# A change to a kernel

A Trainium2 kernel in Tile for eight cores. Each change is traced through the code before it is run; then its result is given, and at the end why.

## The inputs

From the reference program:

~~~python
kernel_name = 'mk_sandwich_d1_jaxref_r8_140a74'
~~~

The reference program's inputs, by name, type and shape, before any split over the cores:

~~~text
L0_attn_x: bfloat16 [2, 1024, 128]
L0_attn_wq: bfloat16 [128, 1024]
L0_attn_wk_down: bfloat16 [128, 64]
L0_attn_wv_down: bfloat16 [128, 64]
L0_attn_wk_up: bfloat16 [32, 128]
L0_attn_wv_up: bfloat16 [32, 128]
L0_attn_wo: bfloat16 [1024, 128]
L0_ffn_gate_weight: bfloat16 [32, 128]
L0_ffn_gate_bias: bfloat16 [32]
L0_ffn_w_gate: bfloat16 [32, 128, 64]
L0_ffn_w_up: bfloat16 [32, 128, 64]
L0_ffn_w_down: bfloat16 [32, 64, 128]
L0_ffn_shared_w_gate: bfloat16 [128, 64]
L0_ffn_shared_w_up: bfloat16 [128, 64]
L0_ffn_shared_w_down: bfloat16 [64, 128]
L0_ffn_anchor_w_gate: bfloat16 [16, 128, 32]
L0_ffn_anchor_w_up: bfloat16 [16, 128, 32]
L0_ffn_anchor_w_down: bfloat16 [16, 32, 128]
~~~

## The kernel

This version passes the check below. Parts that the changes do not touch are left out, as marked.

~~~python
from concourse import mybir
A = mybir.AluOpType
F = mybir.ActivationFunctionType
ENG = mybir.EngineType
BF = mybir.dt.bfloat16
F32 = mybir.dt.float32
I32 = mybir.dt.int32
U32 = mybir.dt.uint32
BIG = 3.0e38
LO, HI = 1.0e-25, 1.0e25
EPS = 1e-5
FILL = 0.6
SWITCH = 109
LNSET = "natural_log_exp_and_others"
SILUSET = "silu_and_others"
HOP = {"pe": 190, "act": 150, "dve": 150, "pool": 80, "dma": 0}
SAME = {"pe": 0, "act": 145, "dve": 128, "pool": 100, "dma": 0}
WINDOW = {"pe": 60, "act": 120, "dve": 120, "pool": 500, "dma": 0}
class Plan:
    def __init__(self):
        self.ops = []
        self.writer = {}
        self.readers = {}
        self.cfg = []
    def op(self, eng, cost, fn, r=(), w=(), after=0, boost=0, cfg="full"):
        i = len(self.ops)
        self.cfg.append(cfg)
        deps = set()
        for k in r:
            if k in self.writer:
                deps.add(self.writer[k])
        for k in w:
            if k in self.writer:
                deps.add(self.writer[k])
            deps.update(self.readers.get(k, ()))
        for k in r:
            self.readers.setdefault(k, []).append(i)
        for k in w:
            self.writer[k] = i
            self.readers[k] = []
        choices = eng if isinstance(eng, dict) else {eng: cost}
        self.ops.append((choices, fn, sorted(deps), after, boost))
    def schedule(self):
        n = len(self.ops)
        users = [[] for _ in range(n)]
        for i, o in enumerate(self.ops):
            for d in o[2]:
                users[d].append(i)
        prio = [0.0] * n
        for i in reversed(range(n)):
            e = min(self.ops[i][0], key=self.ops[i][0].get)
            prio[i] = self.ops[i][0][e] + self.ops[i][4] + max([prio[u] + HOP[e] for u in users[i]], default=0)
        free = {e: 0.0 for e in HOP}
        done = {}
        left = [len(o[2]) for o in self.ops]
        ready = [i for i in range(n) if not left[i]]
        order = []
        shape = "full"
        while ready:
            cand = []
            for i in ready:
                ch, fn, deps, after, _ = self.ops[i]
                best = None
                for e, c in ch.items():
                    if e == "pe" and self.cfg[i].split(">")[0] != shape:
                        c = c + SWITCH
                    t = max([free[e], after] + [done[d][1] + (SAME[e] if done[d][0] == e else HOP[done[d][0]]) for d in deps])
                    if best is None or t + c < best[0]:
                        best = (t + c, t, e)
                cand.append((best[1], best[0], best[2], i))
            t0, _, e0, _ = min(cand)
            same = [c for c in cand if c[2] == e0 and c[0] <= t0 + WINDOW[e0]]
            t, end, e, i = max(same, key=lambda c: (prio[c[3]], -c[3]))
            free[e] = end
            if e == "pe":
                shape = self.cfg[i].split(">")[-1]
            done[i] = (e, end, t)
            order.append((t, i, e))
            ready.remove(i)
            for u in users[i]:
                left[u] -= 1
                if not left[u]:
                    ready.append(u)
        order.sort()
        return order, done
def input_shard_spec():
    return {"L0_attn_x": ("core_a", None, None)}
def kernel(tc, ins, outs):
    nc = tc.nc
    out = outs[0]
    V, S, G, T = nc.vector, nc.scalar, nc.gpsimd, nc.tensor
    p = {k.replace("L0_attn_", "").replace("L0_ffn_", ""): v for k, v in ins.items()}
    with tc.sbuf_pool(name="c", bufs=1) as cp, tc.psum_pool(name="ps", bufs=1) as pp:
        made = {}
        def ct(shape, dt, name):
            if name not in made:
                made[name] = cp.tile(shape, dt, name=name)
            return made[name]
        nbank = [0]
        def bank(b, shape, dt, name):
            nbank[0] += 1
            return pp.tile(shape, dt, name=f"{name}{nbank[0]}", offset=2048 * b)
# ... lines 103 to 113 left out
        biasb = ct([128, 32], BF, "biasb")
# ... lines 115 to 130 left out
        for t, nm in ((gw, "gate"), (uw, "up")):
            nc.sync.dma_start(out=t[:, 0:2048].rearrange("f (e i) -> f e i", e=32), in_=p["w_" + nm].rearrange("e h i -> h e i"))
        for t, nm in ((gw, "gate"), (uw, "up")):
            nc.sync.dma_start(out=t[:, 2048:2560].rearrange("f (e i) -> f e i", e=16), in_=p["anchor_w_" + nm].rearrange("e h i -> h e i"))
# ... lines 135 to 137 left out
        nc.sync.dma_start(out=wd[0:64, 20, :], in_=p["shared_w_down"][:, :])
        def chunk_cols(w_, c):
            if c < 16:
                return w_[:, 0:2048].rearrange("f (q c) -> f q c", c=16)[:, :, c]
            if c < 20:
                return w_[:, 2048:2560].rearrange("f (q c) -> f q c", c=4)[:, :, c - 16]
            return w_[:, 2560:2624]
        P = Plan()
        op = P.op
        ident = ct([128, 128], BF, "ident")
        zt = ct([128, 128], BF, "zt")
        cen = ct([128, 128], BF, "cen")
        dio = ct([128, 32], F32, "dio")
        mhalf = ct([128, 1], F32, "mhalf")
        epst = ct([128, 1], F32, "epst")
        vv = [ct([128, 4, 2, 34], BF, f"vv{h}") for h in range(2)]
        pdiag = [ct([128, 8, 128], BF, f"pdiag{d}") for d in range(4)]
        gs = [ct([128, 8], F32, f"gs{t}") for t in range(2)]
        ones = ct([128, 1], F32, "ones")
        V.memset(ones[:], 1.0)
        V.memset(zt[:], 0.0)
        V.memset(ident[:], 0.0)
        V.memset(epst[:], EPS)
        V.memset(cen[:], -1.0 / 128)
        V.memset(mhalf[:], -0.5)
        for d in range(1, 4):
            V.memset(pdiag[d][:, :, 0:32 * d], 0.0)
        G.iota(dio[:], pattern=[[-4, 32]], base=0, channel_multiplier=1, allow_small_or_imprecise_dtypes=True)
        G.affine_select(out=ident[:], in_=ident[:], compare_op=A.not_equal, fill=1.0, base=0, pattern=[[-1, 128]], channel_multiplier=1)
        G.affine_select(out=cen[:], in_=cen[:], compare_op=A.not_equal, fill=127.0 / 128, base=0, pattern=[[-1, 128]], channel_multiplier=1)
        for h in range(2):
            G.memset(vv[h][:, :, :, 32:33], 1.0)
            G.memset(gs[h][:, 4:8], -BIG)
        def load(name, t):
            op("dma", 1, lambda: None, w=[name], after=t)
        load("pid", 3650)
        load("ident", 1650)
        load("cen", 1900)
        load("x0", 2870)
        load("wq0", 3250)
        load("wq1", 3650)
        load("wku", 3950)
        load("wkd", 4250)
        load("x1", 5050)
        load("wvd", 4850)
        load("wvu", 5000)
        load("wo", 6500)
        load("gwn", 6600)
        load("biasb", 6700)
        load("gw", 14000)
        load("uw", 15000)
# ... lines 189 to 195 left out
        op("dve", 70, lambda: V.tensor_copy(jf[:], ji[:]), ["ji"], ["jf"])
        op("dve", 146, lambda: V.tensor_scalar(sel[:], dio[:], jf[:], None, A.is_equal), ["jf"], ["sel"])
        op("dve", 146, lambda: V.tensor_scalar(cap[:], dio[:], jf[:], None, A.is_le), ["jf"], ["cap"])
        op("dve", 146, lambda: V.tensor_scalar(msk[:], dio[:], jf[:], -1.0e30, A.is_gt, A.mult), ["jf"], ["msk"])
        def evac(dst, src, cost_dve, cost_act, r, w, only=None):
            ch = {"dve": cost_dve, "act": cost_act}
            if only:
                ch = {only: ch[only]}
            box = []
            def fn(e):
                (V.tensor_copy if e == "dve" else S.copy)(dst(), src())
            fn.engine = True
            op(ch, 0, fn, r, w)
        tl = {}
        def alloc(key, b, shape, dt):
            tl[key] = bank(b, shape, dt, key)
            return tl[key]
# ... lines 213 to 219 left out
        gwT = ct([128, 32], BF, "gwT")
        def mm_wqT(a):
            ps = alloc(f"wqT{a}", a, [128, 2, 128], F32)
            for h in range(2):
                T.matmul(ps[:, h, :], lhsT=wq[a // 2][:, 2 * (a % 2) + h, :], rhs=cen[:], start=True, stop=True)
# ... lines 225 to 227 left out
        def turn(key, b, src, n):
            ps = alloc(key, b, [128, n], BF)
            T.transpose(ps[:], src[:], ident[0:n, 0:n])
        op("pe", 27, lambda: turn("upk", 7, wku, 32), ["wku", "ident"], ["b7"], cfg="r32")
        evac(lambda: upk[:], lambda: tl["upk"][:], 81, 100, ["b7"], ["upk"])
        def mm_cen(key, b, src):
            ps = alloc(key, b, [128, 64], F32)
            T.matmul(ps[:], lhsT=cen[:], rhs=src[:], start=True, stop=True)
        op("pe", 60, lambda: mm_cen("wkc", 4, wkd), ["wkd", "cen"], ["b4"])
        evac(lambda: wkc[:], lambda: tl["wkc"][:], 130, 120, ["b4"], ["wkc"])
        def mm_wqk():
            ps = alloc("wqk", 7, [128, 4, 2, 32], F32)
            for h in range(8):
                T.matmul(ps[:, h % 4, h // 4, :], lhsT=wqT[h // 2][:, h % 2, :], rhs=upk[:], start=True, stop=True)
# ... lines 242 to 256 left out
        def mm_xT(h, b):
            ps = alloc(f"xT{h}", b, [128, 512], BF)
            for k in range(4):
                T.transpose(ps[:, 128 * k:128 * k + 128], (x[0] if h == 0 else xh)[:, k, :], ident[:])
        def mm_qx(h, b):
            ps = alloc(f"qx{h}", b, [128, 128], F32)
            for k in range(4):
                T.matmul(ps[:, 32 * k:32 * k + 32], lhsT=x[h][:, k, :], rhs=selr[h][:, k, :], start=True, stop=True)
        def mm_ql(h, b):
            ps = alloc(f"ql{h}", b, [128, 4, 128], F32)
            for i in range(4):
                for k in range(2):
                    T.matmul(ps[64 * k:64 * k + 64, i, :], lhsT=wqk[:, i, :], rhs=qx[h][:], start=True, stop=True, tile_position=(0, 64 * k))
        def mm_kT(h, b):
            ps = alloc(f"kT{h}", b, [128, 256], F32)
            for k in range(2):
                T.matmul(ps[64 * k:64 * k + 64, :], lhsT=wkc[:], rhs=xT[h][:, 256 * k:256 * k + 256], start=True, stop=True, tile_position=(0, 64 * k))
        def mm_v(h, b):
            ps = alloc(f"v{h}", b, [128, 4, 64], F32)
            for k in range(4):
                T.matmul(ps[:, k, :], lhsT=xT[h][:, 128 * k:128 * k + 128], rhs=wvc[:], start=True, stop=True)
        def v_scale(h):
            V.tensor_tensor(vv[h][:, :, :, 0:32], tl[f"v{h}"][:].rearrange("p k (a l) -> p k a l", a=2), rstd[h][:].unsqueeze(2).unsqueeze(3).to_broadcast([128, 4, 2, 32]), A.mult)
        def mm_xr(h, b):
            ps = alloc(f"xr{h}", b, [128, 128], F32)
            for k in range(4):
                T.matmul(ps[32 * k:32 * k + 32, :], lhsT=sel[:], rhs=x[h][:, k, :], start=True, stop=True, tile_position=(0, 32 * k))
        def aggr(h):
            for k in range(4):
                V.bn_aggr(out=mv4[h][:, k, :], in_=st4[h][:, k, :])
        xh = ct([128, 4, 128], BF, "xh")
        def x_side(h, bx, bq, bl, bk, bv):
            def turn_x():
                op("pe", 430 if h == 0 else 264, lambda: mm_xT(h, bx), [f"x{h}" if h == 0 else "xh", "ident"], [f"b{bx}"])
                evac(lambda: xT[h][:], lambda: tl[f"xT{h}"][:], 331, 478, [f"b{bx}"], [f"xT{h}"], only="dve" if h else None)
            def norm_x(k):
                op("dve", 163, lambda: V.tensor_scalar(xh[:, k, :], x[1][:, k, :], rstd[1][:, k:k + 1], None, A.mult), ["x1", "rstd1"], [f"xh{k}", "xh"])
            if h == 0:
                turn_x()
            for k in range(4):
                op("dve", 202, lambda k=k: V.bn_stats(out=st4[h][:, k, :], in_=x[h][:, k, :]), [f"x{h}"], [f"st4{h}{k}"])
            op("dve", 300, lambda: aggr(h), [f"st4{h}{k}" for k in range(4)], [f"mv4{h}"])
            op("act", 190, lambda: S.activation(lnv[h][:], mv4[h][:, :, 1], F.Ln, bias=epst[:]), [f"mv4{h}", "TAB"], [f"lnv{h}"])
            op("act", 97, lambda: S.activation(rstd[h][:], lnv[h][:], F.Exp, scale=-0.5), [f"lnv{h}", "TAB"], [f"rstd{h}"])
            op("dve", 202, lambda: V.tensor_tensor(selr[h][:], sel[:].unsqueeze(1).to_broadcast([128, 4, 32]), rstd[h][:].unsqueeze(2).to_broadcast([128, 4, 32]), A.mult), ["sel", f"rstd{h}"], [f"selr{h}"])
            op("pe", 95, lambda: mm_qx(h, bq), [f"x{h}", f"selr{h}"], [f"b{bq}"])
            evac(lambda: qx[h][:], lambda: tl[f"qx{h}"][:], 198, 158, [f"b{bq}"], [f"qx{h}"])
            op("pe", 230, lambda: mm_ql(h, bl), ["wqk", f"qx{h}"], [f"b{bl}"], cfg="c64")
            evac(lambda: qlat[h][:], lambda: tl[f"ql{h}"][:], 598, 478, [f"b{bl}"], [f"qlat{h}"], only="dve" if h else None)
            if h == 1:
                for k in range(4):
                    norm_x(k)
                turn_x()
            op("pe", 220 if h == 0 else 140, lambda: mm_kT(h, bk), ["wkc", f"xT{h}"], [f"b{bk}"], cfg="c64")
            evac(lambda: kT[h][:], lambda: tl[f"kT{h}"][:], 331, 264, [f"b{bk}"], [f"kT{h}"], only="dve" if h else None)
        def v_side(h, bv):
            op("pe", 135, lambda: mm_v(h, bv), [f"xT{h}", "wvc"], [f"b{bv}"])
            if h == 0:
                op("dve", 335, lambda: v_scale(h), [f"b{bv}", f"rstd{h}"], ["vv00", "vv01"])
            else:
                op("dve", 331, lambda: V.tensor_copy(vv[1][:, :, :, 0:32], tl["v1"][:].rearrange("p k (a l) -> p k a l", a=2)), [f"b{bv}"], ["vv10", "vv11"])
        steps = [(0, k) for k in range(4)] + [(1, k) for k in range(8)]
        pr = {}
        for t, kb in steps:
            pr[t, kb] = pdiag[kb - 4 * t] if kb >= 4 * t else ct([128, 8, 128], BF, f"pr{t}{kb}")
        def PE_MASK(t, d):
            return t == 1 and d == 3
        def dims(t, kb):
            d = kb - 4 * t
            q0 = max(0, 32 * d)
            return d, q0, 128 - q0
        def score(t, kb, b):
            d, q0, w = dims(t, kb)
            ps = alloc(f"s{t}{kb}", b, [128, 2, 512], F32)
            sv = ps[:, :, 0:4 * w].rearrange("p a (h q) -> p a h q", h=4)
            for kv in range(2):
                r = 64 * (kb % 4 // 2) + 32 * kv
                r = slice(r, r + 32)
                c = 128 * (kb % 2)
                T.matmul(sv[:, kv, :, :], lhsT=kT[kb // 4][r, c:c + 128], rhs=qlat[t][r, :, q0:128], start=True, stop=not (d >= 0 and PE_MASK(t, d)), skip_group_check=d >= 0)
            if d >= 0 and PE_MASK(t, d):
                for kv in range(2):
                    T.matmul(sv[:, kv, :, 0:32], lhsT=ident[:], rhs=msk[:].unsqueeze(1).to_broadcast([128, 4, 32]), start=False, stop=True, skip_group_check=True)
        def expo(t, kb):
            d, q0, w = dims(t, kb)
            ps = tl[f"s{t}{kb}"]
            dst = pr[t, kb][:].rearrange("p (a h) q -> p a h q", a=2)
            sc = rstd[0][:, kb:kb + 1] if kb < 4 else 1.0
            if w == 128:
                S.activation(dst.rearrange("p a h q -> p a (h q)"), ps[:], F.Exp, scale=sc)
            else:
                S.activation(dst[:, :, :, q0:128], ps[:, :, 0:4 * w].rearrange("p a (h q) -> p a h q", a=2, h=4), F.Exp, scale=sc)
        def mask(t, kb, e):
            d, q0, w = dims(t, kb)
            p_ = pr[t, kb]
            (V if e == "dve" else G).tensor_tensor(p_[:, :, q0:q0 + 32], p_[:, :, q0:q0 + 32], cap[:].unsqueeze(1).to_broadcast([128, 8, 32]), A.mult)
        def mix(t, kb):
            if kb == 0:
                alloc(f"acc{t}", 4, [128, 8, 33], F32)
            for h in range(8):
                T.matmul(tl[f"acc{t}"][:, h, :], lhsT=pr[t, kb][:, h, :], rhs=vv[kb // 4][:, kb % 4, h // 4, 0:33],
                         start=kb == 0 and h == 0, stop=kb == 4 * t + 3, skip_group_check=True)
        def attend(i):
            t, kb = steps[i]
            d, q0, w = dims(t, kb)
            b = 2 * (i % 2)
            pm = d >= 0 and PE_MASK(t, d)
            prk = f"pd{d}" if d >= 0 else f"pr{t}{kb}"
            op("pe", 2.05 * w + (240 if pm else 0), lambda: score(t, kb, b), [f"kT{kb // 4}", f"qlat{t}"] + (["msk", "ident"] if pm else []), [f"b{b}", f"b{b + 1}"], cfg="row>full" if pm else "row")
            op("act", (144 if kb < 4 else 51) + 6.67 * w, lambda: expo(t, kb), [f"b{b}", f"b{b + 1}", "rstd0", "TAB"], [prk])
            if d >= 0 and not pm:
                def fn(e):
                    mask(t, kb, e)
                fn.engine = True
                op({"pool": 625, "dve": 202}, 0, fn, [prk, "cap"], [prk])
            op("pe", 205, lambda: mix(t, kb), [prk, f"vv{kb // 4}0", f"vv{kb // 4}1"] + (["b4"] if kb else []), ["b4"])
        def stats(t, nm, src, key, bankkey, act=False):
            s6 = ct([128, 6], F32, f"s6{nm}{t}")
            mv = ct([128, 2], F32, f"mv{nm}{t}")
            ve = ct([128, 1], F32, f"ve{nm}{t}")
            r = ct([128, 1], F32, f"r{nm}{t}")
            op("dve", 200, lambda: V.bn_stats(out=s6[:], in_=src()), [bankkey], [f"s6{nm}{t}"])
            op("dve", 75, lambda: V.bn_aggr(out=mv[:], in_=s6[:]), [f"s6{nm}{t}"], [f"mv{nm}{t}"])
            if act:
                op("act", 190, lambda: S.activation(ve[:], mv[:, 1:2], F.Ln, bias=epst[:]), [f"mv{nm}{t}", "TAB3"], [f"ve{nm}{t}"])
                op("act", 97, lambda: S.activation(r[:], ve[:], F.Exp, scale=-0.5), [f"ve{nm}{t}", "TAB3"], [f"r{nm}{t}"])
                return mv, r
            op("dve", 70, lambda: V.tensor_scalar(ve[:], mv[:, 1:2], EPS, None, A.add), [f"mv{nm}{t}"], [f"ve{nm}{t}"])
            op("pool", 505, lambda: G.tensor_tensor(r[:], ve[:], mhalf[:], A.pow), [f"ve{nm}{t}"], [f"r{nm}{t}"])
            return mv, r
        xnT = [ct([128, 128], BF, f"xnT{t}") for t in range(2)]
        x1c = [ct([128, 128], F32, f"x1c{t}") for t in range(2)]
        rec = ct([128, 2, 8], F32, "rec")
        def chain(t, guarded=False):
            yn = ct([128, 8, 32], BF, f"yn{t}")
            yT = ct([128, 2, 128], BF, f"yT{t}")
            x1 = ct([128, 128], F32, f"x1{t}")
            mr = ct([128, 1], F32, f"mr{t}")
            xn = ct([128, 128], BF, f"xn{t}")
            a = f"acc{t}"
            if not guarded:
                op("dve", 115, lambda: V.reciprocal(rec[:, t, :], tl[a][:, :, 32]), ["b4"], [f"rec{t}"])
                op("dve", 335, lambda: V.tensor_tensor(yn[:], tl[a][:, :, 0:32], rec[:, t, :].unsqueeze(2).to_broadcast([128, 8, 32]), A.mult), ["b4", f"rec{t}"], [f"yn{t}"])
            def mm_yT():
                ps = alloc(f"yT{t}", 7, [128, 2, 128], BF)
                for kv in range(2):
                    T.transpose(ps[:, kv, :], yn[:, 4 * kv:4 * kv + 4, :].rearrange("q h l -> q (h l)"), ident[:])
            op("pe", 130, mm_yT, [f"yn{t}"], ["b7"])
            evac(lambda: yT[:], lambda: tl[f"yT{t}"][:], 198, 260, ["b7"], [f"yT{t}"])
            def mm_at():
                ps = alloc(f"at{t}", 7, [128, 128], F32)
                for kv in range(2):
                    T.matmul(ps[:], lhsT=yT[:, kv, :], rhs=wvo[:, kv, :], start=kv == 0, stop=kv == 1)
            op("pe", 130, mm_at, [f"yT{t}", "wvo"], ["b7"])
            mv, r = stats(t, "a", lambda: tl[f"at{t}"][:], f"at{t}", "b7")
            cov, c2, va, vb, r2 = (ct([128, 1], F32, f"{s_}{t}") for s_ in ("cov", "c2", "va", "vb", "rb"))
            junk = ct([128, 128], F32, f"junk{t}")
            op("dve", 202, lambda: V.scalar_tensor_tensor(junk[:], tl[f"at{t}"][:], 2.0 / 128, xc[t][:], A.mult, A.mult, accum_out=cov[:]), ["b7", f"xc{t}"], [f"cov{t}"])
            op("dve", 130, lambda: V.scalar_tensor_tensor(va[:], mv[:, 1:2], r[:], cov[:], A.mult, A.add), [f"mva{t}", f"ra{t}", f"cov{t}"], [f"va{t}"])
            op("dve", 130, lambda: V.scalar_tensor_tensor(vb[:], va[:], r[:], xve[t][:], A.mult, A.add), [f"va{t}", f"ra{t}", f"xve{t}"], [f"vb{t}"])
            op("pool", 505, lambda: G.tensor_tensor(r2[:], vb[:], mhalf[:], A.pow), [f"vb{t}"], [f"rb{t}"])
            op("dve", 263, lambda: V.scalar_tensor_tensor(x1[:], tl[f"at{t}"][:], r[:], xc[t][:], A.mult, A.add), ["b7", f"ra{t}", f"xc{t}"], [f"x1{t}"])
            op("dve", 70, lambda: V.tensor_tensor(mr[:], mv[:, 0:1], r[:], A.mult), [f"mva{t}", f"ra{t}"], [f"mr{t}"])
            op("dve", 256, lambda: V.tensor_scalar(xn[:], x1[:], mr[:], r2[:], A.subtract, A.mult), [f"x1{t}", f"mr{t}", f"rb{t}"], [f"xn{t}"])
            op("dve", 70, lambda: V.tensor_tensor(c2[:], xmv[t][:, 0:1], mr[:], A.subtract), [f"mr{t}", f"xmv{t}"], [f"c2{t}"])
            op("pool", 574, lambda: G.tensor_scalar(x1c[t][:], x1[:], c2[:], None, A.add), [f"x1{t}", f"c2{t}"], [f"x1c{t}"])
            def mm_xn():
                ps = alloc(f"xnT{t}", 7, [128, 128], BF)
                T.transpose(ps[:], xn[:], ident[:])
            op("pe", 70, mm_xn, [f"xn{t}"], ["b7"])
            evac(lambda: xnT[t][:], lambda: tl[f"xnT{t}"][:], 131, 158, ["b7"], [f"xnT{t}"])
        cwb = [ct([128, 2, 128], BF, f"cwb{t}") for t in range(2)]
        def route(t, rb, between=None):
            rk = f"b{rb}"
            def n(s):
                return f"{s}{t}"
            th, s2, wsel, oh = (ct([128, 32], F32, n(s)) for s in ("th", "s2", "wsel", "oh"))
            sc = ct([128, 4, 8], F32, n("sc"))
            sc2 = ct([128, 4, 8], F32, n("sc2"))
            scf = sc[:].rearrange("p a b -> p (a b)")
            scg = sc2[:].rearrange("p a b -> p (a b)")
            top = ct([128, 4, 8], F32, n("top"))
            g8, t8 = ct([128, 8], F32, n("g8")), ct([128, 8], F32, n("t8"))
            pen = ct([128, 4], F32, n("pen"))
            wsum, wsc, rw = (ct([128, 1], F32, n(s)) for s in ("wsum", "wsc", "rw"))
            cw = ct([128, 32, 4], BF, n("cw"))
            cwa = ct([128, 16, 8], BF, n("cwa"))
            lgk = n("lg")
            def mm_lg():
                ps = alloc(lgk, rb, [128, 32], F32)
                T.matmul(ps[:], lhsT=xnT[t][:], rhs=gwT[:], start=True, stop=True)
            if t == 0:
                P.last_fill = mm_lg
            op("pe", 60, mm_lg, [n("xnT"), "gwT"], [rk])
            op("act", 78, lambda: S.activation(th[:], tl[lgk][:], F.Tanh, scale=0.5), [rk, "TAB2"], [n("th")])
            op("dve", 102, lambda: V.scalar_tensor_tensor(scf, th[:], 0.5, biasb[:], A.mult, A.add), [n("th"), "biasb"], [n("sc")])
            op("pool", 177, lambda: G.tensor_scalar(s2[:], th[:], 0.5, 0.5, A.mult, A.add), [n("th")], [n("s2")])
            def tops4():
                for g in range(4):
                    V.max(out=top[:, g, :], in_=sc[:, g, :])
            op("dve", 308, tops4, [n("sc")], [n("top")])
            op("dve", 73, lambda: V.tensor_tensor(gs[t][:, 0:4], top[:, :, 0], top[:, :, 1], A.add), [n("top")], [n("gs")])
            op("dve", 77, lambda: V.max(out=g8[:], in_=gs[t][:]), [n("gs")], [n("g8")])
            op("dve", 131, lambda: V.tensor_scalar(pen[:], gs[t][:, 0:4], g8[:, 1:2], -BIG, A.is_lt, A.mult), [n("g8")], [n("pen")])
            op("dve", 102, lambda: V.tensor_tensor(sc2[:], sc[:], pen[:].unsqueeze(2).to_broadcast([128, 4, 8]), A.add), [n("pen"), n("sc")], [n("sc2")])
            op("dve", 102, lambda: V.max(out=t8[:], in_=scg), [n("sc2")], [n("t8")])
            op("dve", 163, lambda: V.scalar_tensor_tensor(wsel[:], scg, t8[:, 5:6], s2[:], A.is_ge, A.mult, accum_out=wsum[:]), [n("t8"), n("sc2"), n("s2")], [n("wsel"), n("wsum")])
            op("dve", 146, lambda: V.tensor_scalar(oh[:], scg, t8[:, 0:1], 0.1, A.is_ge, A.mult), [n("t8"), n("sc2")], [n("oh")])
            op("dve", 70, lambda: V.tensor_scalar(wsc[:], wsum[:], 1e-20, 5.0, A.add, A.mult), [n("wsum")], [n("wsc")])
            op("dve", 75, lambda: V.reciprocal(rw[:], wsc[:]), [n("wsc")], [n("rw")])
            ohp = oh[:].rearrange("p (l two) -> p l two", two=2)
            op("pool", 400, lambda: G.tensor_tensor(cwa[:], ohp[:, :, 0:1].to_broadcast([128, 16, 8]), ohp[:, :, 1:2].to_broadcast([128, 16, 8]), A.add), [n("oh")], [n("cwa")])
            op("dve", 240, lambda: V.tensor_scalar(cw[:], wsel[:].unsqueeze(2).to_broadcast([128, 32, 4]), rw[:], None, A.mult), [n("wsel"), n("rw")], [n("cw")])
            def mm_cb():
                ps = alloc(n("cb"), rb, [128, 2, 128], F32)
                T.matmul(ps[:, 0, :], lhsT=cw[:].rearrange("t e r -> t (e r)"), rhs=ident[:], start=True, stop=True)
                T.matmul(ps[:, 1, :], lhsT=cwa[:].rearrange("t e r -> t (e r)"), rhs=ident[:], start=True, stop=True)
            if between:
                between()
            op("pe", 132, mm_cb, [n("cw"), n("cwa")], [rk])
            evac(lambda: cwb[t][:], lambda: tl[n("cb")][:], 331, 264, [rk], [n("cwb")])
        def size(g):
            return (128, 4, 512) if g < 5 else (64, 1, 128)
        sg = {(t, g): ct([128, 512], BF, f"sg{t}{g}") for t in range(2) for g in range(6)}
        npair = [0]
        PAIRS = ((0, 1), (2, 3), (4, 5))
        def hidden(t, g, cast=False, cw_eng=("dve", "pool")):
            m, n, N = size(g)
            bg, bu = PAIRS[npair[0] % 3]
            npair[0] += 1
            a = sg[t, g][0:m, 0:N]
            key = f"sg{t}{g}"
            def mm(nm, b, w_):
                ps = alloc(f"{nm}{t}{g}", b, [128, 512], F32)
                for c in range(n):
                    T.matmul(ps[0:m, 128 * c:128 * c + 128], lhsT=chunk_cols(w_, 4 * g + c), rhs=xnT[t][:], start=True, stop=True)
            op("pe", 66 * n, lambda: mm("g", bg, gw), [f"xnT{t}", "gw"], [f"b{bg}"])
            op("pe", 66 * n, lambda: mm("u", bu, uw), [f"xnT{t}", "uw"], [f"b{bu}"])
            op("act", 40 + 0.86 * N, lambda: S.activation(a, tl[f"g{t}{g}"][0:m, 0:N], F.Silu), [f"b{bg}", "TAB2"], [key])
            if cast:
                u_ = ct([128, 512], BF, f"uc{t}{g}")
                op("act", 40 + 0.86 * N, lambda: S.copy(u_[0:m, 0:N], tl[f"u{t}{g}"][0:m, 0:N]), [f"b{bu}"], [f"uc{t}{g}"])
                def mul(e):
                    (V if e == "dve" else G).tensor_tensor(a, a, u_[0:m, 0:N], A.mult)
                mul.engine = True
                op({"dve": 0.52 * N + 70, "pool": 2.16 * N}, 0, mul, [key, f"uc{t}{g}"], [key])
            else:
                op("dve", 1.05 * N + 65, lambda: V.tensor_tensor(a, a, tl[f"u{t}{g}"][0:m, 0:N], A.mult), [key, f"b{bu}"], [key])
        def weigh(t, g, eng=None):
            key = f"sg{t}{g}"
            ch = {"dve": 335, "pool": 1107}
            if eng:
                ch = {eng: ch[eng]}
            def fn(e):
                a3 = sg[t, g][:].rearrange("p (c t) -> p c t", c=4)
                (V if e == "dve" else G).tensor_tensor(a3, a3, cwb[t][:, g // 4, :].unsqueeze(1).to_broadcast([128, 4, 128]), A.mult)
            fn.engine = True
            op(ch, 0, fn, [key, f"cwb{t}"], [key])
        def down(t, g, first, last, b):
            m, n, N = size(g)
            def fn():
                if first:
                    alloc(f"o{t}", b, [128, 128], F32)
                for c in range(n):
                    T.matmul(tl[f"o{t}"][:], lhsT=sg[t, g][0:m, 128 * c:128 * c + 128], rhs=wd[0:m, 4 * g + c, :],
                             start=first and c == 0, stop=last and c == n - 1)
            op("pe", 66 * n, fn, [f"sg{t}{g}", "wd"] + ([] if first else [f"b{b}"]), [f"b{b}"])
        res = [ct([128, 128], BF, f"res{t}") for t in range(2)]
        def fin(t, b, act):
            oc = ct([128, 128], F32, f"oc{t}")
            mv3, r3 = stats(t, "c", lambda: tl[f"o{t}"][:], f"o{t}", f"b{b}", act=act)
            op("dve", 256, lambda: V.tensor_scalar(oc[:], tl[f"o{t}"][:], mv3[:, 0:1], None, A.subtract), [f"b{b}", f"mvc{t}"], [f"oc{t}"])
            op("dve", 263, lambda: V.scalar_tensor_tensor(res[t][:], oc[:], r3[:], x1c[t][:], A.mult, A.add), [f"oc{t}", f"rc{t}", f"x1c{t}"], [f"res{t}"])
        x_side(0, 5, 4, 3, 2, 5)
        op("pe", 33, lambda: mm_cen("wvc", 4, wvd), ["wvd", "cen"], ["b4"])
        evac(lambda: wvc[:], lambda: tl["wvc"][:], 130, 120, ["b4"], ["wvc"])
        v_side(0, 5)
        attend(0)
        attend(1)
# ... lines 536 to 539 left out
        def residual(h):
            op("pe", 70, lambda: mm_xr(h, 5), ["sel", f"x{h}"], ["b5"], cfg="col")
            op("dve", 200, lambda: V.bn_stats(out=xs6[h][:], in_=tl[f"xr{h}"][:]), ["b5"], [f"xs6{h}"])
            op("dve", 75, lambda: V.bn_aggr(out=xmv[h][:], in_=xs6[h][:]), [f"xs6{h}"], [f"xmv{h}"])
            op("dve", 258, lambda: V.tensor_scalar(xc[h][:], tl[f"xr{h}"][:], xmv[h][:, 0:1], None, A.subtract), ["b5", f"xmv{h}"], [f"xc{h}"])
            op("dve", 70, lambda: V.tensor_scalar(xve[h][:], xmv[h][:, 1:2], EPS, None, A.add), [f"xmv{h}"], [f"xve{h}"])
        residual(0)
        op("pe", 16, lambda: turn("upv", 7, wvu, 32), ["wvu", "ident"], ["b7"], cfg="r32")
        evac(lambda: upv[:], lambda: tl["upv"][:], 81, 100, ["b7"], ["upv"], only="dve")
        def mm_wvo():
            ps = alloc("wvo", 5, [128, 2, 128], F32)
            for h in range(4):
                T.matmul(ps[32 * h:32 * h + 32, :, :], lhsT=upv[:], rhs=wo[:, h::4, :], start=True, stop=True, tile_position=(0, 32 * h))
        op("pe", 160, mm_wvo, ["upv", "wo"], ["b5"], cfg="col")
        evac(lambda: wvo[:], lambda: tl["wvo"][:], 331, 264, ["b5"], ["wvo"], only="dve")
        op("pe", 16, lambda: turn("gwT", 5, gwn, 32), ["gwn", "ident"], ["b5"], cfg="r32")
        evac(lambda: gwT[:], lambda: tl["gwT"][:], 81, 100, ["b5"], ["gwT"], only="dve")
        residual(1)
        chain(0)
        for i in range(4, 12):
            attend(i)
        op("act", 1283, lambda: S.preload_act_table_set(SILUSET), [], ["TAB", "TAB2"])
        chain(1)
        recc = ct([128, 2, 8], F32, "recc")
        okj = ct([128, 2, 8], F32, "okj")
        okc = ct([128, 1], F32, "okc")
        oki = ct([1, 1], I32, "oki")
        def mm_ok():
            ps = alloc("ok", 6, [1, 1], F32)
            T.matmul(ps[:], lhsT=okc[:], rhs=ones[:], start=True, stop=True)
        def count_ok():
            op("pool", 177, lambda: G.tensor_scalar(recc[:], rec[:], LO, HI, A.max, A.min), ["rec0", "rec1"], ["recc"])
            op("dve", 102, lambda: V.scalar_tensor_tensor(okj[:], recc[:], 1.0, rec[:], A.mult, A.is_equal, accum_out=okc[:]), ["recc", "rec0", "rec1"], ["okc"])
            op("pe", 60, mm_ok, ["okc"], ["b6"])
            op("dve", 70, lambda: V.tensor_copy(oki[:], tl["ok"][:]), ["b6"], ["oki"])
        route(0, 6, count_ok)
        CAST0 = (1, 4)
        CAST1 = (0, 1, 2, 3)
        for g in range(6):
            hidden(0, g, g in CAST0)
        for g in range(5):
            weigh(0, g)
        route(1, 7)
        for g in range(6):
            hidden(1, g, g in CAST1)
        for i, g in enumerate((5, 0, 1, 2, 3, 4)):
            down(0, g, i == 0, i == 5, 6)
        fin(0, 6, False)
        for g in range(5):
            weigh(1, g)
        for i, g in enumerate((5, 0, 1, 2, 3, 4)):
            down(1, g, i == 0, i == 5, 7)
        op("act", 1283, lambda: S.preload_act_table_set(LNSET), [], ["TAB2", "TAB3"])
        fin(1, 7, True)
        order, done = P.schedule()
        with tc.manual_schedule(engines={ENG.PE, ENG.Activation, ENG.DVE, ENG.Pool}):
            warm = bank(6, [128, 128], F32, "warm")
            def fill(n):
                for _ in range(n):
                    T.matmul(warm[:], lhsT=zt[:], rhs=zt[:], start=True, stop=True)
            fill(22)
            pe = [o for o in order if o[2] == "pe"]
            gap = {pe[k][1]: pe[k + 1][0] - done[pe[k][1]][1] for k in range(len(pe) - 1)}
            filling = True
            for t_, i, e in order:
                fn = P.ops[i][1]
                filling = filling and fn is not P.last_fill
                fn(e) if getattr(fn, "engine", False) else fn()
                if filling and gap.get(i, 0) > 150:
                    fill(int((gap[i] - 60) * (0.9 if t_ < 8000 else FILL) / 60))
        def guarded_attention(t):
            K = 512 * (t + 1)
# ... lines 612 to 617 left out
            yn = ct([128, 8, 32], BF, f"yn{t}")
            G.iota(past[:, 0:K], pattern=[[1, K]], base=-512 * t, channel_multiplier=-4, allow_small_or_imprecise_dtypes=True)
            V.tensor_scalar(past[:, 0:K], past[:, 0:K], jf[:], -1.0e30, A.is_gt, A.mult)
            for h in range(8):
                kv, i = h // 4, h % 4
                for c in range(2 * t + 2):
                    r = 64 * (c % 2) + 32 * kv
                    ps = bank(c, [128, 256], F32, "gs")
                    T.matmul(ps[:], lhsT=qlat[t][r:r + 32, i, :], rhs=(kTn if c < 2 else kT[1])[r:r + 32, :], start=True, stop=True)
                    V.tensor_tensor(sm[:, 256 * c:256 * c + 256], ps[:], past[:, 256 * c:256 * c + 256], A.add)
# ... lines 628 to 631 left out
                for kb in range(4 * t + 4):
                    T.transpose(pst[:, 128 * kb:128 * kb + 128], pq[:, 128 * kb:128 * kb + 128], ident[:])
                V.tensor_copy(pT[:, 0:K], pst[:, 0:K])
                pa = bank(4, [128, 33], F32, "ga")
                for kb in range(4 * t + 4):
                    T.matmul(pa[:], lhsT=pT[:, 128 * kb:128 * kb + 128], rhs=vv[kb // 4][:, kb % 4, kv, 0:33], start=kb == 0, stop=kb == 4 * t + 3)
                V.reciprocal(rl[:], pa[:, 32:33])
                V.tensor_scalar(yn[:, h, :], pa[:, 0:32], rl[:], None, A.mult)
        engines = [ENG.PE, ENG.Activation, ENG.DVE, ENG.Pool]
        good = nc.values_load(oki[0:1, 0:1], engines=engines, min_val=0, max_val=2048)
        with tc.If(good < 2048):
# ... lines 643 to 645 left out
            for k in range(4):
                V.tensor_scalar(xf[:, k, :], x[0][:, k, :], rstd[0][:, k:k + 1], None, A.mult)
            ps = bank(0, [128, 512], BF, "gx")
            for k in range(4):
                T.transpose(ps[:, 128 * k:128 * k + 128], xf[:, k, :], ident[:])
            V.tensor_copy(xT[0][:], ps[:])
            mm_kT(0, 1)
            V.tensor_copy(kTn[:], tl["kT0"][:])
            guarded_attention(0)
            guarded_attention(1)
            S.preload_act_table_set(SILUSET)
            P = Plan()
            op = P.op
            for t in range(2):
                chain(t, True)
                route(t, 6 + t)
                for g in range(6):
                    hidden(t, g)
                for g in range(5):
                    weigh(t, g, "dve")
                for g in range(6):
                    down(t, g, g == 0, g == 5, 6 + t)
                fin(t, 6 + t, False)
            for ch, fn, _, _, _ in P.ops:
                fn("dve" if "dve" in ch else "act") if getattr(fn, "engine", False) else fn()
        every = [ct([128, 8, 128], BF, f"every{t}") for t in range(2)]
        outv = out.rearrange("b (t p j) f -> t p b j f", t=2, p=128, j=4)
        with tc.collective(replica_groups=[list(range(8))], shared_outs=[every[0][:], every[1][:]], sems=2) as cc:
# ... lines 674 to 678 left out
~~~

## The check

Each version is built for the chip and then run in the instruction-level simulator with its race detector on. The run must end, and the outputs must be finite and agree with the reference within bounds. A version can fail by a data race, a semaphore race, a deadlock, NaN or inf, wrong values, a read of memory that it has not written, or a refusal by the build. The simulator fills memory that was never written with NaN and refuses most reads of bytes that still belong to an earlier tile. Tile gives a tile its slot at its first write; tiles of one tag take their slots in the order in which the code first writes them, while other ready work may be reordered; a deadlock over slots is found when the kernel is built.

## Change 1, to the kernel above

~~~diff
--- before.py
+++ after.py
@@ -7,6 +7,7 @@
 I32 = mybir.dt.int32
 U32 = mybir.dt.uint32
 BIG = 3.0e38
+NT = 2
 LO, HI = 1.0e-25, 1.0e25
 EPS = 1e-5
 FILL = 0.6
@@ -152,7 +153,7 @@
         epst = ct([128, 1], F32, "epst")
         vv = [ct([128, 4, 2, 34], BF, f"vv{h}") for h in range(2)]
         pdiag = [ct([128, 8, 128], BF, f"pdiag{d}") for d in range(4)]
-        gs = [ct([128, 8], F32, f"gs{t}") for t in range(2)]
+        gs = [ct([128, 2, 8], F32, f"gs{t}") for t in range(2)]
         ones = ct([128, 1], F32, "ones")
         V.memset(ones[:], 1.0)
         V.memset(zt[:], 0.0)
@@ -167,7 +168,18 @@
         G.affine_select(out=cen[:], in_=cen[:], compare_op=A.not_equal, fill=127.0 / 128, base=0, pattern=[[-1, 128]], channel_multiplier=1)
         for h in range(2):
             G.memset(vv[h][:, :, :, 32:33], 1.0)
-            G.memset(gs[h][:, 4:8], -BIG)
+            G.memset(gs[h][:, :, 4:8], -BIG)
+        spread = [[ct([128, 128], BF, f"spread{k}{a}") for a in range(2)] for k in range(NT)]
+        part = ct([128, 128], BF, "part")
+        def band(t, first, width, value):
+            G.memset(t[:], value)
+            G.affine_select(out=t[:], in_=t[:], compare_op=A.is_ge, fill=0.0, base=width * first, pattern=[[1, 128]], channel_multiplier=-width)
+            G.affine_select(out=t[:], in_=t[:], compare_op=A.is_ge, fill=0.0, base=width - 1 - width * first, pattern=[[-1, 128]], channel_multiplier=width)
+        for k in range(NT):
+            band(spread[k][0], 64 * k, 4, 1.0)
+            band(spread[k][1], 64 * k + 32, 8, 0.1)
+            band(part, 64 * k + 48, 8, 0.1)
+            G.tensor_tensor(spread[k][1][:], spread[k][1][:], part[:], A.add)
         def load(name, t):
             op("dma", 1, lambda: None, w=[name], after=t)
         load("pid", 3650)
@@ -315,6 +327,11 @@
                 op("dve", 335, lambda: v_scale(h), [f"b{bv}", f"rstd{h}"], ["vv00", "vv01"])
             else:
                 op("dve", 331, lambda: V.tensor_copy(vv[1][:, :, :, 0:32], tl["v1"][:].rearrange("p k (a l) -> p k a l", a=2)), [f"b{bv}"], ["vv10", "vv11"])
+        warm = bank(6, [128, 128], F32, "warm")
+        def fill(n):
+            for _ in range(n):
+                T.matmul(warm[:], lhsT=zt[:], rhs=zt[:], start=True, stop=True)
+        FILLS = (2, 2, 1, 1, 3, 3, 3, 3, 3, 2, 1, 0)
         steps = [(0, k) for k in range(4)] + [(1, k) for k in range(8)]
         pr = {}
         for t, kb in steps:
@@ -369,7 +386,10 @@
                     mask(t, kb, e)
                 fn.engine = True
                 op({"pool": 625, "dve": 202}, 0, fn, [prk, "cap"], [prk])
-            op("pe", 205, lambda: mix(t, kb), [prk, f"vv{kb // 4}0", f"vv{kb // 4}1"] + (["b4"] if kb else []), ["b4"])
+            op("pe", 205, lambda: mix(t, kb), [prk, f"vv{kb // 4}0", f"vv{kb // 4}1", f"fl{i - 2}"] + (["b4"] if kb else []), ["b4", f"mix{i}"])
+            n = FILLS[i]
+            if n:
+                op("pe", 66 * n, lambda: fill(n), [f"mix{i}"], [f"fl{i}"])
         def stats(t, nm, src, key, bankkey, act=False):
             s6 = ct([128, 6], F32, f"s6{nm}{t}")
             mv = ct([128, 2], F32, f"mv{nm}{t}")
@@ -426,55 +446,73 @@
             op("pe", 70, mm_xn, [f"xn{t}"], ["b7"])
             evac(lambda: xnT[t][:], lambda: tl[f"xnT{t}"][:], 131, 158, ["b7"], [f"xnT{t}"])
         cwb = [ct([128, 2, 128], BF, f"cwb{t}") for t in range(2)]
-        def route(t, rb, between=None):
+        def route(ts, rb, between=None):
             rk = f"b{rb}"
+            m = len(ts)
+            t0 = "".join(map(str, ts))
             def n(s):
-                return f"{s}{t}"
-            th, s2, wsel, oh = (ct([128, 32], F32, n(s)) for s in ("th", "s2", "wsel", "oh"))
-            sc = ct([128, 4, 8], F32, n("sc"))
-            sc2 = ct([128, 4, 8], F32, n("sc2"))
-            scf = sc[:].rearrange("p a b -> p (a b)")
-            scg = sc2[:].rearrange("p a b -> p (a b)")
-            top = ct([128, 4, 8], F32, n("top"))
-            g8, t8 = ct([128, 8], F32, n("g8")), ct([128, 8], F32, n("t8"))
-            pen = ct([128, 4], F32, n("pen"))
-            wsum, wsc, rw = (ct([128, 1], F32, n(s)) for s in ("wsum", "wsc", "rw"))
-            cw = ct([128, 32, 4], BF, n("cw"))
-            cwa = ct([128, 16, 8], BF, n("cwa"))
+                return f"{s}{t0}"
+            th, s2, sc, sc2, wsel = (ct([128, m, 32], F32, n(s)) for s in ("th", "s2", "sc", "sc2", "wsel"))
+            top = ct([128, m, 4, 8], F32, n("top"))
+            g8, t8 = ct([128, m, 8], F32, n("g8")), ct([128, m, 8], F32, n("t8"))
+            lt = ct([128, m, 4], F32, n("lt"))
+            wsum, wsc, rw = (ct([128, m], F32, n(s)) for s in ("wsum", "wsc", "rw"))
+            cwT = ct([128, 128], BF, n("cwT"))
+            cwm = ct([128, 2, 64], BF, n("cwm"))
             lgk = n("lg")
             def mm_lg():
-                ps = alloc(lgk, rb, [128, 32], F32)
-                T.matmul(ps[:], lhsT=xnT[t][:], rhs=gwT[:], start=True, stop=True)
-            if t == 0:
-                P.last_fill = mm_lg
-            op("pe", 60, mm_lg, [n("xnT"), "gwT"], [rk])
-            op("act", 78, lambda: S.activation(th[:], tl[lgk][:], F.Tanh, scale=0.5), [rk, "TAB2"], [n("th")])
-            op("dve", 102, lambda: V.scalar_tensor_tensor(scf, th[:], 0.5, biasb[:], A.mult, A.add), [n("th"), "biasb"], [n("sc")])
-            op("pool", 177, lambda: G.tensor_scalar(s2[:], th[:], 0.5, 0.5, A.mult, A.add), [n("th")], [n("s2")])
-            def tops4():
-                for g in range(4):
-                    V.max(out=top[:, g, :], in_=sc[:, g, :])
-            op("dve", 308, tops4, [n("sc")], [n("top")])
-            op("dve", 73, lambda: V.tensor_tensor(gs[t][:, 0:4], top[:, :, 0], top[:, :, 1], A.add), [n("top")], [n("gs")])
-            op("dve", 77, lambda: V.max(out=g8[:], in_=gs[t][:]), [n("gs")], [n("g8")])
-            op("dve", 131, lambda: V.tensor_scalar(pen[:], gs[t][:, 0:4], g8[:, 1:2], -BIG, A.is_lt, A.mult), [n("g8")], [n("pen")])
-            op("dve", 102, lambda: V.tensor_tensor(sc2[:], sc[:], pen[:].unsqueeze(2).to_broadcast([128, 4, 8]), A.add), [n("pen"), n("sc")], [n("sc2")])
-            op("dve", 102, lambda: V.max(out=t8[:], in_=scg), [n("sc2")], [n("t8")])
-            op("dve", 163, lambda: V.scalar_tensor_tensor(wsel[:], scg, t8[:, 5:6], s2[:], A.is_ge, A.mult, accum_out=wsum[:]), [n("t8"), n("sc2"), n("s2")], [n("wsel"), n("wsum")])
-            op("dve", 146, lambda: V.tensor_scalar(oh[:], scg, t8[:, 0:1], 0.1, A.is_ge, A.mult), [n("t8"), n("sc2")], [n("oh")])
+                ps = alloc(lgk, rb, [128, m, 32], F32)
+                for k, t in enumerate(ts):
+                    T.matmul(ps[:, k, :], lhsT=xnT[t][:], rhs=gwT[:], start=True, stop=True)
+            def mm_T():
+                ps = alloc(n("cT"), rb, [128, 128], BF)
+                T.transpose(ps[:], cwm[:].rearrange("p a b -> p (a b)"), ident[:])
+            def mm_cb():
+                ps = alloc(n("cb"), rb, [128, m, 2, 128], F32)
+                for k in range(m):
+                    for a in range(2):
+                        T.matmul(ps[:, k, a, :], lhsT=spread[k][a][:], rhs=cwT[:], start=True, stop=True)
+            def bias():
+                return biasb[:].unsqueeze(1).to_broadcast([128, m, 32])
+            def per_token(ap, w_):
+                return ap.to_broadcast([128, m, w_])
+            def tops():
+                for k in range(m):
+                    for g in range(4):
+                        V.max(out=top[:, k, g, :], in_=sc[:, k, 8 * g:8 * g + 8])
+            def max_g8():
+                for k in range(m):
+                    V.max(out=g8[:, k, :], in_=gs[ts[0]][:, k, :])
+            def max_t8():
+                for k in range(m):
+                    V.max(out=t8[:, k, :], in_=sc2[:, k, :])
+            def weights():
+                for k in range(m):
+                    V.scalar_tensor_tensor(wsel[:, k, :], sc2[:, k, :], t8[:, k, 5:6], s2[:, k, :], A.is_ge, A.mult, accum_out=wsum[:, k:k + 1])
+            gst = gs[ts[0]]
+            w1 = 70 + 32 * m
+            op("pe", 25 + 25 * m, mm_lg, [f"xnT{t}" for t in ts] + ["gwT"], [rk])
+            op("act", 50 + 27 * m, lambda: S.activation(th[:], tl[lgk][:], F.Tanh, scale=0.5), [rk, "TAB2"], [n("th")])
+            op("dve", w1, lambda: V.scalar_tensor_tensor(sc[:], th[:], 0.5, bias(), A.mult, A.add), [n("th"), "biasb"], [n("sc")])
+            op("pool", 100 + 77 * m, lambda: G.tensor_scalar(s2[:], th[:], 0.5, 0.5, A.mult, A.add), [n("th")], [n("s2")])
+            op("dve", 308 * m, tops, [n("sc")], [n("top")])
+            op("dve", 68 + 4 * m, lambda: V.tensor_tensor(gst[:, 0:m, 0:4], top[:, :, :, 0], top[:, :, :, 1], A.add), [n("top")], [n("gs")])
+            op("dve", 77 * m, max_g8, [n("gs")], [n("g8")])
+            op("dve", 68 + 4 * m, lambda: V.tensor_tensor(lt[:], gst[:, 0:m, 0:4], per_token(g8[:, :, 1:2], 4), A.is_lt), [n("g8")], [n("lt")])
+            op("dve", w1, lambda: V.scalar_tensor_tensor(sc2[:].rearrange("p m (g e) -> p (m g) e", g=4), lt[:].rearrange("p m g -> p (m g)").unsqueeze(2).to_broadcast([128, 4 * m, 8]), -BIG, sc[:].rearrange("p m (g e) -> p (m g) e", g=4), A.mult, A.add), [n("lt"), n("sc")], [n("sc2")])
+            op("dve", 102 * m, max_t8, [n("sc2")], [n("t8")])
+            op("dve", 163 * m, weights, [n("t8"), n("sc2"), n("s2")], [n("wsel"), n("wsum")])
+            op("dve", w1, lambda: V.tensor_tensor(cwm[:, 0:m, 32:64].rearrange("p m (w l) -> p m l w", w=2), sc2[:].rearrange("p m (l w) -> p m l w", w=2), t8[:, :, 0:1].unsqueeze(3).to_broadcast([128, m, 16, 2]), A.is_ge), [n("t8"), n("sc2")], [n("cwm1")])
             op("dve", 70, lambda: V.tensor_scalar(wsc[:], wsum[:], 1e-20, 5.0, A.add, A.mult), [n("wsum")], [n("wsc")])
             op("dve", 75, lambda: V.reciprocal(rw[:], wsc[:]), [n("wsc")], [n("rw")])
-            ohp = oh[:].rearrange("p (l two) -> p l two", two=2)
-            op("pool", 400, lambda: G.tensor_tensor(cwa[:], ohp[:, :, 0:1].to_broadcast([128, 16, 8]), ohp[:, :, 1:2].to_broadcast([128, 16, 8]), A.add), [n("oh")], [n("cwa")])
-            op("dve", 240, lambda: V.tensor_scalar(cw[:], wsel[:].unsqueeze(2).to_broadcast([128, 32, 4]), rw[:], None, A.mult), [n("wsel"), n("rw")], [n("cw")])
-            def mm_cb():
-                ps = alloc(n("cb"), rb, [128, 2, 128], F32)
-                T.matmul(ps[:, 0, :], lhsT=cw[:].rearrange("t e r -> t (e r)"), rhs=ident[:], start=True, stop=True)
-                T.matmul(ps[:, 1, :], lhsT=cwa[:].rearrange("t e r -> t (e r)"), rhs=ident[:], start=True, stop=True)
+            op("dve", w1, lambda: V.tensor_tensor(cwm[:, 0:m, 0:32], wsel[:], per_token(rw[:].unsqueeze(2), 32), A.mult), [n("wsel"), n("rw")], [n("cwm0")])
             if between:
                 between()
-            op("pe", 132, mm_cb, [n("cw"), n("cwa")], [rk])
-            evac(lambda: cwb[t][:], lambda: tl[n("cb")][:], 331, 264, [rk], [n("cwb")])
+            op("pe", 70, mm_T, [n("cwm0"), n("cwm1")], [rk])
+            evac(lambda: cwT[:], lambda: tl[n("cT")][:], 131, 158, [rk], [n("cwT")])
+            op("pe", 132 * m, mm_cb, [n("cwT")], [rk])
+            for k, t in enumerate(ts):
+                evac(lambda t=t: cwb[t][:], lambda k=k: tl[n("cb")][:, k, :, :], 331, 264, [rk], [f"cwb{t}"])
         def size(g):
             return (128, 4, 512) if g < 5 else (64, 1, 128)
         sg = {(t, g): ct([128, 512], BF, f"sg{t}{g}") for t in range(2) for g in range(6)}
@@ -520,6 +558,8 @@
                 for c in range(n):
                     T.matmul(tl[f"o{t}"][:], lhsT=sg[t, g][0:m, 128 * c:128 * c + 128], rhs=wd[0:m, 4 * g + c, :],
                              start=first and c == 0, stop=last and c == n - 1)
+            if t == 0 and first:
+                P.last_fill = fn
             op("pe", 66 * n, fn, [f"sg{t}{g}", "wd"] + ([] if first else [f"b{b}"]), [f"b{b}"])
         res = [ct([128, 128], BF, f"res{t}") for t in range(2)]
         def fin(t, b, act):
@@ -572,16 +612,16 @@
             op("dve", 102, lambda: V.scalar_tensor_tensor(okj[:], recc[:], 1.0, rec[:], A.mult, A.is_equal, accum_out=okc[:]), ["recc", "rec0", "rec1"], ["okc"])
             op("pe", 60, mm_ok, ["okc"], ["b6"])
             op("dve", 70, lambda: V.tensor_copy(oki[:], tl["ok"][:]), ["b6"], ["oki"])
-        route(0, 6, count_ok)
         CAST0 = (1, 4)
         CAST1 = (0, 1, 2, 3)
         for g in range(6):
             hidden(0, g, g in CAST0)
+        count_ok()
+        route((0, 1), 7)
+        for g in range(6):
+            hidden(1, g, g in CAST1)
         for g in range(5):
             weigh(0, g)
-        route(1, 7)
-        for g in range(6):
-            hidden(1, g, g in CAST1)
         for i, g in enumerate((5, 0, 1, 2, 3, 4)):
             down(0, g, i == 0, i == 5, 6)
         fin(0, 6, False)
@@ -593,10 +633,6 @@
         fin(1, 7, True)
         order, done = P.schedule()
         with tc.manual_schedule(engines={ENG.PE, ENG.Activation, ENG.DVE, ENG.Pool}):
-            warm = bank(6, [128, 128], F32, "warm")
-            def fill(n):
-                for _ in range(n):
-                    T.matmul(warm[:], lhsT=zt[:], rhs=zt[:], start=True, stop=True)
             fill(22)
             pe = [o for o in order if o[2] == "pe"]
             gap = {pe[k][1]: pe[k + 1][0] - done[pe[k][1]][1] for k in range(len(pe) - 1)}
@@ -656,9 +692,10 @@
             S.preload_act_table_set(SILUSET)
             P = Plan()
             op = P.op
+            chain(0, True)
+            chain(1, True)
+            route((0, 1), 7)
             for t in range(2):
-                chain(t, True)
-                route(t, 6 + t)
                 for g in range(6):
                     hidden(t, g)
                 for g in range(5):
~~~

### Trace

1. The hunks, in order.
- `NT = 2`; `gs` becomes [128, 2, 8], with its memset on `[:, :, 4:8]`.
- New SBUF tiles `spread[k][a]` and `part`, built on Pool by `band`.
- `warm` (bank 6) and `fill` move earlier; `FILLS` is new.
- `attend`: `mix` reads `fl{i-2}`, writes `mix{i}`, and a fill op follows.
- `route` serves both tokens tiles at once: new `cwm`, `cwT`, `lt`; its bank passes to 7 in the main call.
- `P.last_fill` moves from `mm_lg` to the first `down(0, ...)`.
- The call order changes: `count_ok()` is called alone, then `route((0, 1), 7)`.
- The old definition of `warm` is removed; the guarded path runs both chains, then one route.

2. `gs`. Who writes columns 0:4 and 4:8 of both rows? The memset gives -BIG to 4:8 of rows 0 and 1; `gst[:, 0:m, 0:4]` with m = 2 gives the rest. `max_g8` reads 8 values at k = 0 and k = 1, all written. `gs[1]` is no longer read by route, which is harmless.

3. `band`. For `spread[0][0]`, first = 0, width = 4: the conditions are f - 4p >= 0 and 3 - f + 4p >= 0, so row p holds ones at f = 4p..4p+3. Row 31 ends at 127, and later rows are zero. For k = 1 the band covers rows 64..95. `spread[k][1]` covers rows 64k+32..64k+47 with width 8, and `part` rows 64k+48..64k+63; the sum holds both. `part` is rewritten for k = 1 after the k = 0 add reads it. These calls are outside the manual schedule, and Tile tracks that write-after-read dependency. All operands are SBUF, so Pool may take them.

4. Does `cwm` agree with that layout? Columns 0:32 of each k hold normalised `wsel`. The other write goes to 32 + 16w + l for expert 2l + w. For expert 5, l = 2 and w = 1, so the column is 50, which is row 2 of `part`'s band; it spreads to f = 16..23. The old `cwa` placed the pair (4, 5) at the same f. The factor 0.1 now sits in `spread`. All 128 columns of `cwm` are written before `mm_T`, by keys `cwm0` and `cwm1`.

5. PSUM shapes in route. `lg` is [128, 2, 32] fp32 = 256 bytes. `cT` is 128 bf16 = 256 bytes. `cb` is 2 x 2 x 128 x 4 = 2048 bytes, exactly one bank. The four `cb` matmuls write disjoint columns and each is its own group; the Trainium skill (PSUM page) says a first matmul clears bits, not data, so finished columns keep their values. That closes a suspicion of lost sums.

6. Vector operands. `lt` is 1 where a group is below the second best, so `lt * -BIG + sc` reproduces the old penalty; 3.0e38 stays finite in fp32. Merging `p m (g e)` to `p (m g) e` has strides 32 and 8 with four groups, which merge. `t8[:, :, 0:1].unsqueeze(3)` broadcasts to [128, 2, 16, 2]. `accum_out=wsum[:, k:k + 1]` fills both columns before `wsc` reads them. Keys `cwb0` and `cwb1` are written by two evacuations, matching `weigh`.

7. The fills in `attend`. At i = 0, `fl-2` has no writer and is ignored. At i = 5, mix waits for `fl3`, issued earlier on PE. At i = 11, n = 0, so nothing is added. `fl10` has no reader, but it is ready right after mix 10. No cycle appears in these keys.

8. Bank 6. Which tile is first placed over `warm`? Before the change, `route(0, 6, count_ok)` put `lg0` there, and the loop stopped filling at that op: `filling = filling and fn is not P.last_fill` with `P.last_fill = mm_lg`. Now the route is in bank 7, and the first printed later user is `mm_ok`: `alloc("ok", 6, [1, 1], F32)`. Filling continues to `down(0, 5)`, and that op writes b6, so in the plan it depends on `mm_ok` and on the copy to `oki`. Hence `mm_ok` always precedes the point where filling stops. No plan key connects fills with b6.

9. Is a gap fill really issued between the two? Take the end of the last exp as 0. Mix 11 ends near 355 and `rec1` near 660; `recc` on Pool adds 150 + 177, and `okj` can start near 1070. DVE is not yet held by hidden multiplications, because the SILU table load ends only near 145 + 1283 = 1428. So `mm_ok` falls near 1300 to 1400. `down(0, 5)` needs `sg05`, the sixth hidden group. Three bank pairs let PE run groups 0 to 2 ahead; group 3 writes b0 and b1 and waits for a Silu (480) and a multiply (602) of group 0, ending near 2600. PE meanwhile has little but `yT1` and `at1`, separated by evacuations of about 200 plus hops. A gap above 160 gives at least one fill: int((160 - 60) * 0.6 / 60) = 1. Fills after `mm_ok` are therefore very likely.

10. What follows from such a fill? `warm` is one tile, called once with a fixed offset, and `ok` is another over the same 2 KiB bank. A tile is released only after all its accessors, so the placement of `ok` at its first write waits for the last access of `warm`. That access is a fill placed after `mm_ok` on PE, whose order the manual schedule fixes. Each waits for the other. Were the placement allowed instead, a fill between `mm_ok` and the copy would overwrite `ok`'s bytes.

11. A late user of bank 6 in lines 536 to 539 cannot be judged, since those lines are left out. The step 10 cycle does not rest on them.

12. The guarded route. Both chains finish before the route reads `xnT0` and `xnT1`, and bank 7 is taken in plan order. Outputs `o0` and `o1` take banks 6 and 7 afterwards. That closes.

13. Weighing. The route arithmetic, spreads and bank sizes hold. The fault is the stop mark of the fills, moved past `mm_ok` while that op now opens bank 6. The expected first failure is a slot deadlock found at the build; an illegal access to another tile's bytes is the second candidate. A pass remains possible only if no gap fill falls after `mm_ok`, or if overlapping fixed offsets are tolerated.

Verdict before the run: it deadlocks (chance of passing: 24 in 100).

### Result

The version deadlocked.

~~~text
concourse.bass_interp.DeadlockException: Deadlock detected!
Tile ok52_801 (needed by I-802, InstMatmult from kernel.py::609) is waiting for a slot of tag 'offset=12288 bytes=2048 bufs=1 align_bytes=32' of pool 'ps' (bufs=1); all of that tag's slots are held by warm1_240.
If the tiles on a line above must be live at the same time, raise bufs= for their tag or give some of them another tag.
If tiles on the same bytes must be live at the same time, give one of them other bytes, for example with offset= or a larger ring window.
Core 0, ins I-806, InstMatmult from kernel.py::530 deadlocked waiting for instruction I-802, InstMatmult from kernel.py::609 to start in instruction I-806
Core 0, ins I-807, InstMatmult from kernel.py::530 deadlocked waiting for instruction I-806, InstMatmult from kernel.py::530 to start in instruction I-807
Core 0, ins I-808, InstMatmult from kernel.py::530 deadlocked waiting for instruction I-807, InstMatmult from kernel.py::530 to start in instruction I-808
Core 0, ins I-817, InstMatmult from kernel.py::530 deadlocked waiting for instruction I-816, InstMatmult from kernels/tile_own_3
~~~

## Trying a fix

Step 10 found it: I-802 needs ok52_801, whose offset 12288 is bank 6, held by warm1_240 while step 9's fills follow `mm_ok`. The message is cut. Bank 7 for `ok`, with matching keys, leaves bank 6 to the fills until `down`, as the moved stop mark intends.

~~~diff
--- before.py
+++ after.py
@@ -606,11 +606,11 @@
         oki = ct([1, 1], I32, "oki")
         def mm_ok():
-            ps = alloc("ok", 6, [1, 1], F32)
+            ps = alloc("ok", 7, [1, 1], F32)
             T.matmul(ps[:], lhsT=okc[:], rhs=ones[:], start=True, stop=True)
         def count_ok():
             op("pool", 177, lambda: G.tensor_scalar(recc[:], rec[:], LO, HI, A.max, A.min), ["rec0", "rec1"], ["recc"])
             op("dve", 102, lambda: V.scalar_tensor_tensor(okj[:], recc[:], 1.0, rec[:], A.mult, A.is_equal, accum_out=okc[:]), ["recc", "rec0", "rec1"], ["okc"])
-            op("pe", 60, mm_ok, ["okc"], ["b6"])
-            op("dve", 70, lambda: V.tensor_copy(oki[:], tl["ok"][:]), ["b6"], ["oki"])
+            op("pe", 60, mm_ok, ["okc"], ["b7"])
+            op("dve", 70, lambda: V.tensor_copy(oki[:], tl["ok"][:]), ["b7"], ["oki"])
         CAST0 = (1, 4)
         CAST1 = (0, 1, 2, 3)
~~~

The `b7` keys put `ok` after the evacuation of `xnT1` and its copy to `oki` before `mm_lg`, so bank 7 closes in plan order. The next tile on bank 6 is `o0`, exactly where filling stops. The unread `fl10` has no key before `down`, but becomes ready far earlier. The remaining risk is a fault in the new routing that the deadlock hid; its arithmetic held in steps 3 to 6, so a pass is likely. Chance of passing: 85 in 100.

The patched version passed the check.

The run confirms that the bank cycle is gone and that the new routing is accepted by the simulator; the patched version was not run on a chip. The patch cures the fault and keeps the moved stop mark. It gives up one freedom: `mm_ok` now waits for the evacuation of `xnT1`, and `mm_lg` waits for the copy to `oki`. The run does not show that `fl10` is ordered before `down` by any key.

## Why change 1 failed

The rule, from Tile's slot behaviour and borne out by the message: a tile keeps its slot until its last access, and a tile over the same bytes waits for that release.

Before the change the stop mark protected these lines. Filling ended at `mm_lg`, the first printed use of bank 6 after `warm`, and `mm_ok` came after it.

On a chip. The build stops while the instructions are being ordered, so no program exists and nothing reaches a chip.

The trace in hindsight. The forecast was right, by the true cause. Steps 8 to 10 decided it: the stop mark lies beyond `mm_ok`, fills run between, and one `warm` spans both.

Step 9 is false in "ending near 2600": from its own 1428, 145 + 480 + 150 + 603 gives about 2806. The longer wait only strengthens its point.

Step 9's gap was an estimate; the message supports it by showing `warm` still holding the slot. The doubt in step 13 about overlapping offsets is settled: they are not tolerated for tiles that must be live at the same time. Step 11's left-out lines did not matter. The alternative in step 10, a fill overwriting `ok`, cannot arise in the patched version, where `ok` lies in bank 7 and no fill writes there.

To carry over. When a change moves the point at which filler matmuls stop, or moves another tile into their bank, check that the shared filler tile's last write still precedes that bank's next tile in the fixed PE order.
